# Prologue reshaped for batch 0: rotary embedding moved to the Vector engine, the current-key copy taken earlier, and the routing-weight transpose moved into the first window with its own ring slot

A Trainium2 kernel in raw Bass, reviewed for correctness before it was run.

## The reference

~~~python
import numpy as np
import jax
import jax.numpy as jnp
def _softmax(x, axis=-1):
    return jax.nn.softmax(x, axis=axis)
def _gelu(x):
    return jax.nn.gelu(x, approximate=True)
def _silu(x):
    return jax.nn.silu(x)
def _sigmoid(x):
    return jax.nn.sigmoid(x)
def _layernorm(x, axis=-1, eps=1e-05):
    m = jnp.mean(x, axis=axis, keepdims=True)
    v = jnp.var(x, axis=axis, keepdims=True)
    return (x - m) / jnp.sqrt(v + eps)
def _scatter_add(tgt, idx, src, axis=0):
    return tgt.at[idx].add(src)
def _segment_sum(src, seg, n):
    return jax.ops.segment_sum(src, seg, n)
kernel_name = 'mk_prb_d1_jaxref_r8_a1d580'
def setup_inputs(seed: int=0):
    np.random.seed(seed)
    _w = jnp.asarray
    def _L0_attn_setup():
        import jax, jax.numpy as jnp
        import numpy as np
        N_EMBED = 256
        N_HEAD = 16
        HEAD_DIM = N_EMBED // N_HEAD
        BATCH, SEQ = (2, 256)
        def _rotate_half(t):
            d = t.shape[-1] // 2
            x1, x2 = (t[..., :d], t[..., d:])
            return jnp.concatenate([-x2, x1], axis=-1)
        key = jax.random.key(seed)
        k1, k2, k3 = jax.random.split(key, 3)
        x = jax.random.normal(k1, (BATCH, SEQ, N_EMBED), dtype=jnp.float32)
        w_attn = jax.random.normal(k2, (N_EMBED, (N_HEAD + 2) * HEAD_DIM), dtype=jnp.float32) * N_EMBED ** (-0.5)
        w_out = jax.random.normal(k3, (N_EMBED, N_EMBED), dtype=jnp.float32) * N_EMBED ** (-0.5)
        return {'x': x, 'w_attn': w_attn, 'w_out': w_out}
    _L0_attn_in = _L0_attn_setup()
    def _L0_ffn_setup():
        import jax, jax.numpy as jnp
        import numpy as np
        TOP_K = 8
        NUM_EXPERTS = 32
        key = jax.random.key(seed)
        k1, k2, k3, k4, k5 = jax.random.split(key, 5)
        B, S, D, M, E = (4, 128, 256, 96, NUM_EXPERTS)
        return {'hidden_states': jax.random.normal(k1, (B, S, D), dtype=jnp.float32), 'gate_kernel': jax.random.normal(k2, (D, E), dtype=jnp.float32) * 0.02, 'gate_proj': jax.random.normal(k3, (E, D, M), dtype=jnp.float32) * 0.02, 'up_proj': jax.random.normal(k4, (E, D, M), dtype=jnp.float32) * 0.02, 'down_proj': jax.random.normal(k5, (E, M, D), dtype=jnp.float32) * 0.02}
    _L0_ffn_in = _L0_ffn_setup()
    _d = {'L0_attn_x': _L0_attn_in['x'], 'L0_attn_w_attn': _L0_attn_in['w_attn'], 'L0_attn_w_out': _L0_attn_in['w_out'], 'L0_ffn_gate_kernel': _L0_ffn_in['gate_kernel'], 'L0_ffn_gate_proj': _L0_ffn_in['gate_proj'], 'L0_ffn_up_proj': _L0_ffn_in['up_proj'], 'L0_ffn_down_proj': _L0_ffn_in['down_proj']}
    _x0 = _d['L0_attn_x']
    _d['L0_attn_x'] = jax.random.normal(jax.random.fold_in(jax.random.key(seed), 1), (4, 512, 256), dtype=_x0.dtype)
    del _x0
    return _d
def reference(L0_attn_x, L0_attn_w_attn, L0_attn_w_out, L0_ffn_gate_kernel, L0_ffn_gate_proj, L0_ffn_up_proj, L0_ffn_down_proj):
    def _L0_attn_ref(x, w_attn, w_out):
        import jax, jax.numpy as jnp
        import numpy as np
        N_EMBED = 256
        N_HEAD = 16
        HEAD_DIM = N_EMBED // N_HEAD
        BATCH, SEQ = (2, 256)
        def _rotate_half(t):
            d = t.shape[-1] // 2
            x1, x2 = (t[..., :d], t[..., d:])
            return jnp.concatenate([-x2, x1], axis=-1)
        B, T, E = x.shape
        H, hd = (N_HEAD, HEAD_DIM)
        qkv = x @ w_attn
        q = qkv[..., :H * hd].reshape(B, T, H, hd).transpose(0, 2, 1, 3)
        k = qkv[..., H * hd:(H + 1) * hd].reshape(B, T, 1, hd).transpose(0, 2, 1, 3)
        v = qkv[..., (H + 1) * hd:].reshape(B, T, 1, hd).transpose(0, 2, 1, 3)
        pos = 10000.0 ** ((-2.0 * jnp.arange(0, hd, 2, dtype=jnp.float32) - 1.0) / hd)
        angles = jnp.arange(T, dtype=jnp.float32)[:, None] * pos[None, :]
        rot = jnp.concatenate([angles, angles], axis=-1)
        cos, sin = (jnp.cos(rot), jnp.sin(rot))
        q = q * cos + _rotate_half(q) * sin
        k = k * cos + _rotate_half(k) * sin
        scores = jnp.matmul(q, jnp.swapaxes(k, -1, -2)) * hd ** (-0.5)
        attn = jax.nn.softmax(scores, axis=-1)
        out = jnp.matmul(attn, v)
        out = out.transpose(0, 2, 1, 3).reshape(B, T, E)
        return out @ w_out
    def _L0_ffn_ref(hidden_states, gate_kernel, gate_proj, up_proj, down_proj):
        import jax, jax.numpy as jnp
        import numpy as np
        TOP_K = 8
        NUM_EXPERTS = 32
        B, S, D = hidden_states.shape
        T = B * S
        x2d = hidden_states.reshape(T, D)
        router_logits = x2d @ gate_kernel
        routing_weights = jax.nn.softmax(router_logits, axis=-1)
        routing_weights, selected_experts = jax.lax.top_k(routing_weights, TOP_K)
        routing_weights = routing_weights / jnp.sum(routing_weights, axis=-1, keepdims=True)
        flat_experts = selected_experts.reshape(-1)
        sort_idx = jnp.argsort(flat_experts)
        token_rows = sort_idx // TOP_K
        sorted_inputs = jnp.take(x2d, token_rows, axis=0)
        group_sizes = jnp.bincount(flat_experts, length=NUM_EXPERTS).astype(jnp.int32)
        w0 = jax.lax.ragged_dot(sorted_inputs, gate_proj, group_sizes, preferred_element_type=jnp.float32)
        w1 = jax.lax.ragged_dot(sorted_inputs, up_proj, group_sizes, preferred_element_type=jnp.float32)
        inter = jax.nn.silu(w0) * w1
        expert_out = jax.lax.ragged_dot(inter, down_proj, group_sizes, preferred_element_type=jnp.float32)
        unsorted = jnp.take(expert_out, jnp.argsort(sort_idx), axis=0)
        per_token = unsorted.reshape(T, TOP_K, D)
        output = jnp.einsum('BKE,BK->BE', per_token.astype(jnp.float32), routing_weights.astype(jnp.float32))
        return output.reshape(B, S, D)
    x = L0_attn_x
    xn = _layernorm(x, axis=-1)
    x = x + _L0_attn_ref(xn, L0_attn_w_attn, L0_attn_w_out) + _L0_ffn_ref(xn, L0_ffn_gate_kernel, L0_ffn_gate_proj, L0_ffn_up_proj, L0_ffn_down_proj)
    return x
_drawn_inputs = setup_inputs
def setup_inputs(seed=0):
    import zlib
    import numpy as np
    out = dict(_drawn_inputs(seed))
    spreads = {}
    factors = {'L0_ffn_gate_kernel': 8.0,
     'L0_ffn_gate_proj': 8.0,
     'L0_ffn_up_proj': 8.0,
     'L0_ffn_down_proj': 8.0,
     'L0_attn_w_out': 2.686}
    for name, (base, spread) in spreads.items():
        noise = np.random.default_rng([zlib.crc32(name.encode()), seed]).standard_normal(out[name].shape)
        drawn = base * np.exp(spread * noise) if base else spread * noise
        out[name] = jnp.asarray(drawn.astype(out[name].dtype))
    for name, factor in factors.items():
        out[name] = (out[name] * factor).astype(out[name].dtype)
    return out
~~~

## The kernel before

This version passed the check below.

Parts that the change does not touch are left out, as marked.

~~~python
from contextlib import ExitStack
import numpy as np
import concourse.bass as bass
from concourse import mybir
F32 = mybir.dt.float32
F32R = mybir.dt.float32r
BF16 = mybir.dt.bfloat16
FP16 = mybir.dt.float16
ALU = mybir.AluOpType
ACT = mybir.ActivationFunctionType
AX = mybir.AxisListType
P = 128
NB, T, D = 4, 512, 256
BLK = T // P
DC = D // P
H, HD = 16, 16
HALF = HD // 2
NQK = (H + 1) * HD
NQKV = (H + 2) * HD
E, M, TOPK = 32, 96, 8
NPROJ = NQKV + E
HID = E * M
NCH = HID // P
GE = 4
GH = GE * M
GC = GH // P
NG = E // GE
HS = 64
KS = 3 * HD
KM = KS + 2
PAIRS = H // 2
VW = 32
SCALE = HD ** -0.5
EPS = 1e-5
RINGS = 3
RING_OFF = ("norm", "xn", "rope", "split", "route", "exp", "pv", "m", "div", "lo",
            "kS", "next")
def prologue_steps():
    steps = ["norm", "xn", "xT0", "lo.xT0", "xT1", "lo.xT1", "proj0", "proj1", "proj2", "proj3", "rope0", "rope1", "rope2", "split0",
             "kT", "kS", "qT0", "qT1"]
    steps += [f"S0.{s}" for s in range(2 * BLK)] + ["m0", "split1", "qT2", "route0"]
    steps += [f"S1.{s}" for s in range(2 * BLK)]
    steps.insert(steps.index("S1.5"), "qmT0")
    for n in (1, 2, 3):
        steps.insert(steps.index(f"S1.{2 * n}"), f"route{n}")
    return [(0, name) for name in steps + ["wT", "next"]]
PREPARE = {(0, 1): ["norm"], (0, 5): ["xn"], (0, 7): ["xT0"], (1, 0): ["lo.xT0"], (1, 3): ["xT1"], (1, 4): ["lo.xT1"],
           (2, 2): ["proj0"], (2, 5): ["proj1"], (2, 7): ["proj2"], (3, 1): ["proj3"], (3, 2): ["rope0"],
           (3, 5): ["rope1"], (4, 1): ["rope2"], (4, 3): ["route0"], (4, 5): ["route1", "split0"], (4, 7): ["route2"],
           (5, 1): ["kT"], (5, 2): ["route3"], (5, 7): ["kS"], (6, 3): ["wT"], (6, 6): ["split1"]}
FINISH = {(1, 6): ["oT0"], (1, 7): ["lo.oT0"], (2, 3): ["oT1"], (2, 4): ["lo.oT1"], (3, 3): ["out0"], (3, 6): ["out1"]}
def window_plan(first=False, last=False):
    def pair(u):
        return u // PAIRS, u % PAIRS
    slots = []
    for u in range(PAIRS):
        (ds, ps), (dq, pq), (dm, pm), (dp, pp), (dt, pt) = (pair(u + n) for n in (2, 3, 1, -1, -2))
        at = {0: [(0, "exp0"), (0, "exp1")], 1: [(dp, f"pv{pp}.0")], 2: [(dt, f"turn{pt}")],
              3: [(0, "exp2"), (0, "exp3"), (dt, f"div{pt}")], 4: [(dm, f"qmT{pm}")], 5: [(dp, f"pv{pp}.1")], 6: [(dq, f"qT{pq}")]}
        steps = []
        for n in range(2 * BLK):
            before = at.get(n, []) if n in (0, 3) else []
            if n == 0:
                before = [(dm, f"m{pm}")] + before
            steps += before + [(ds, f"S{ps}.{n}")] + ([] if before else at.get(n, []))
            steps += [(1, name) for name in PREPARE.get((u, n), [])]
            steps += [(-1, name) for name in FINISH.get((u, n), [])]
        if u == PAIRS - 1:
            steps.append((1, "next"))
        slots.append([(ahead, name) for ahead, name in steps
                      if not (first and ahead < 0) and not (last and ahead > 0)])
    return slots
def on_ring(name):
    return not name.startswith(RING_OFF)
def ring_order(steps, banks=None):
    order, uses = {}, [0] * RINGS
    for place, step in enumerate(st for st in steps if on_ring(st[1])):
        bank = banks[step][0] if banks else place % RINGS
        order[step] = bank, uses[bank], place
        uses[bank] += 1
    return order, uses
PROLOGUE = prologue_steps()
EPILOGUE = ["turn6 pv7.0 pv7.1 div6", "turn7 div7", "oT0 lo.oT0", "oT1 lo.oT1", "out0", "out1"]
EPILOGUE = [[(-1, name) for name in names.split()] for names in EPILOGUE]
FIRST_PLAN, PLAN, LAST_PLAN = window_plan(first=True), window_plan(), window_plan(last=True)
ORDER0, USES0 = ring_order(PROLOGUE)
ORDER, USES = ring_order(sum(PLAN, []))
FIRST_ORDER, FIRST_USES = ring_order(sum(FIRST_PLAN, []), ORDER)
LAST_ORDER, LAST_USES = ring_order(sum(LAST_PLAN, []))
END_ORDER, END_USES = ring_order(sum(EPILOGUE, []), {step: (RINGS - 1,) for step in sum(EPILOGUE, [])})
USED0 = [USES0[i] + FIRST_USES[i] - USES[i] for i in range(RINGS)]
ALL_USES = [USED0[i] + USES[i] * (NB - 1) + LAST_USES[i] + END_USES[i] for i in range(RINGS)]
def program(nc, x, w_attn, w_out, gate_kernel, gate_proj, up_proj, down_proj, cos, sin, ident, sel, out):
    down_rows = down_proj.rearrange("e m d -> (e m) d")
    xT_dram = nc.dram_tensor("xT_spill", (NB, P, 2 * DC * T), F32, kind="Internal").ap()
    acc_dram = nc.dram_tensor("acc_spill", (NB, P, BLK * D), F32, kind="Internal").ap()
    with ExitStack() as ctx:
        def sb(name, shape, dt=F32, where=ctx):
            return where.enter_context(nc.sbuf_tensor(name, shape, dt))
        def psum(name, shape):
            return ctx.enter_context(nc.psum_tensor(name, shape, F32))
        def sems(names):
            return [ctx.enter_context(nc.semaphore(name)) for name in names.split()]
        identf = sb("identf", [P, P])
        identb = sb("identb", [P, P], BF16)
# ... lines 106 to 112 left out
        ph1 = ExitStack()
        cs = sb("cs", [P, 2, BLK, HD], where=ph1)
        wa_hi, wa_lo = (sb(n, [P, DC, NPROJ], F32R, ph1) for n in ("wa_hi", "wa_lo"))
        xs = sb("xs", [P, BLK, D], where=ph1)
# ... lines 117 to 189 left out
        PRO = (ORDER0, lambda bank: 0, 0)
# ... lines 191 to 201 left out
        def ring_use(win, ahead, name):
# ... lines 203 to 206 left out
            raise KeyError(name)
        def ring_wait(eng, which, win, ahead, names, but=None):
            latest = {}
            for name in sorted(names.split(), key=lambda name: next(
# ... lines 211 to 213 left out
            for bank, n in latest.items():
                if bank != but:
                    eng.wait_ge(which[bank], n + 1)
        def windows(eng, step):
            def window(b, plan):
                for u, steps in enumerate(plan):
                    for ahead, name in steps:
                        step(win_at(b), b, u, b + ahead, ahead, name)
            for ahead, name in PROLOGUE:
                step((PRO,), 0, None, 0, ahead, name)
            window(0, FIRST_PLAN)
            with eng.Fori(1, NB - 1) as b:
                window(b, PLAN)
            window(NB - 1, LAST_PLAN)
        def epilogue(step, c):
            if c < len(EPILOGUE):
                for ahead, name in EPILOGUE[c]:
                    step(win_at(NB), NB, None, NB + ahead, ahead, name)
        def chunks(b, n):
            return max(NCH * b + n, 0) if isinstance(b, int) else NCH * b + n
        def wait_apart(eng, semaphore, value):
            eng.wait_ge(semaphore, value)
            eng.sem_inc(waited_apart, 1)
        groups = [("g", g) for g in range(NG)]
        for g in range(NG):
            groups += [("u", g), ("d", g)]
        order = {key: n for n, key in enumerate(groups)}
        def group_at(n):
            kind, g = groups[n]
            raw = stage[:, n % 3, :].rearrange("p (r d) -> p r d", r=GC if kind == "d" else DC)
            if kind == "g":
                return [raw] + [w[:, :, g * GH:(g + 1) * GH] for w in (g_hi, g_lo)]
            return [raw] + [(up_w if kind == "u" else down_w)(g, part) for part in range(2)]
        def rotated(half):
            heads = slice(half * H // 2, (half + 1) * H // 2)
            return rot_c[:].rearrange("p b (h d) -> p b h d", d=HD)[:, :, heads, :], qa[:, :, heads, :]
        block = ctx.enter_context(nc.Block())
        @block.sync
        def _(sp):
            def tok(a, b):
                return a[bass.ds(b, 1), :, :].rearrange("o (b p) d -> p (o b) d", p=P)
            def row(a, b):
                return a[bass.ds(b, 1), :, :].rearrange("o p n -> p (o n)")
            def load_x(j):
                sp.wait_ge(xn_done, BLK * j)
                sp.dma_start(xs[:], tok(x, j)).then_inc(x_in, 16)
            def load_group(n):
                kind, g = groups[n]
                if n >= 3:
                    sp.wait_ge(lo_done, n - 2)
                slot = stage[:, n % 3, :]
                if kind == "d":
                    to = slot.rearrange("p (r d) -> p r d", r=GC)
                    rows = down_rows[g * GH:(g + 1) * GH, :].rearrange("(r p) d -> p r d", p=P)
                    sp.dma_start(to[:, 0:2, :], rows[:, 0:2, :]).then_inc(stage_in[n % 3], 16)
                    sp.dma_start(to[:, 2:GC, :], rows[:, 2:GC, :]).then_inc(stage_in[n % 3], 16)
                else:
                    w = gate_proj if kind == "g" else up_proj
                    for c in range(DC):
                        sp.dma_start(slot[:, c * GH:(c + 1) * GH].rearrange("p (e m) -> p e m", e=GE),
                                     w[g * GE:(g + 1) * GE, c * P:(c + 1) * P, :].rearrange("e p m -> p e m")
                                     ).then_inc(stage_in[n % 3], 16)
            def load_residual(i):
                sp.wait_ge(acc_out, 16 * i)
                sp.dma_start(acc[:], tok(x, i)).then_inc(acc_in, 16)
            def flat(xT):
                return xT.rearrange("p a c t -> p (a c t)").bitcast(F32)
            def spill_xT(win, j, ahead):
                ring_wait(sp, ring_taken, win, ahead, "xT0 xT1")
                if isinstance(j, int) and j == 0:
                    sp.dma_start(flat(xT2[:, 0]), flat(xT)).then_inc(xT_out, 16)
                else:
                    sp.dma_start(row(xT_dram, j), flat(xT)).then_inc(xT_out, 16)
            def spill_acc(i):
                ring_wait(sp, ring_taken, win_at(i + 1), -1, "out0 out1")
                sp.dma_start(row(acc_dram, i), acc[:].rearrange("p b d -> p (b d)")).then_inc(acc_out, 16)
            sp.dma_start(xs[:], tok(x, 0)).then_inc(x_in, 16)
            sp.dma_start(w_raw[:, :, 0:NQKV], w_attn.rearrange("(c p) n -> p c n", p=P)).then_inc(w_in, 16)
            sp.dma_start(w_raw[:, :, NQKV:NPROJ], gate_kernel.rearrange("(c p) n -> p c n", p=P)).then_inc(w_in, 16)
            sp.dma_start(identf[:], ident).then_inc(consts_in, 16)
            sp.dma_start(cs[:, 0, :, :], cos).then_inc(consts_in, 16)
            sp.dma_start(cs[:, 1, :, :], sin).then_inc(consts_in, 16)
            sp.dma_start(w_raw[:, :, NPROJ:NPROJ + D], w_out.rearrange("(c p) n -> p c n", p=P)).then_inc(w_in, 16)
            sp.dma_start(sel_sb[:], sel).then_inc(consts_in, 16)
# ... lines 298 to 335 left out
                load_group(n)
            spill_acc(NB - 1)
            for n in range(NG + 8, NG + 10):
                load_group(n)
            sp.wait_ge(acc_out, 16 * NB)
            sp.dma_start(acc2[:].rearrange("p b d -> p (b d)"), row(acc_dram, 0)).then_inc(acc2_in, 16)
            for n in range(NG + 10, len(groups)):
                load_group(n)
            with sp.Fori(0, NB - 2) as b:
                load_batch(b + 2)
                store(b)
                load_acc(b + 1)
            store(NB - 2)
            load_acc(NB - 1)
            store(NB - 1)
            sp.wait_ge(out_done, 32 * NB)
        @block.gpsimd
        def _(pool):
            nc.gpsimd.memset(mhalf[:], -0.5).then_inc(fixed, 1)
            nc.gpsimd.memset(qa[:].rearrange("p b h s -> p (b h) s")[:, :, KS:HS], 0.0).then_inc(fixed, 1)
            kav = ka[:].rearrange("p b t s -> p (b t) s")
            nc.gpsimd.memset(kav[:, :, KS:KM], 1.0).then_inc(fixed, 1)
            nc.gpsimd.memset(kav[:, :, KM:HS], 0.0).then_inc(fixed, 1)
            nc.gpsimd.memset(v_new[:, :, HD:HD + 1], 1.0).then_inc(fixed, 1)
            nc.gpsimd.memset(kT_new[:].bitcast(F32), 0.0).then_inc(fixed, 1)
            nc.gpsimd.memset(kT_cur[:].bitcast(F32), 0.0).then_inc(fixed, 1)
            nc.gpsimd.memset(v_new[:, :, HD + 1:VW], 0.0).then_inc(fixed, 1)
            rc, rs = (t[:].rearrange("p b (h d) -> p b h d", d=HD) for t in (rot_c, rot_s))
            xv = qkv[:, :, 0:NQK].rearrange("p b (h d) -> p b h d", d=HD)
            k_both = rc[:, :, H, :].unsqueeze(2).to_broadcast([P, BLK, 2, HD])
            def table(which, lo, hi):
                return cs[:, which, :, lo:hi].unsqueeze(2).to_broadcast([P, BLK, H + 1, hi - lo])
            def step(win, b, u, j, ahead, name):
                if name == "norm":
                    wait_apart(pool, mv_done, BLK * j + BLK)
                    nc.gpsimd.tensor_scalar(veps[:], mv[:, :, 1], EPS, None, ALU.add).then_inc(veps_done, 1)
                    pool.wait_ge(veps_done, j + 1)
                    pool.wait_ge(xn_done, BLK * j)
                    nc.gpsimd.tensor_tensor(rstd[:], veps[:], mhalf[:], ALU.pow).then_inc(rstd_done, 1)
                    if u is None:
                        split_wa()
                elif name == "rope0":
                    ring_wait(pool, ring_taken, win, ahead, "proj0 proj1 proj2 proj3")
                    pool.wait_ge(qhi_done, 4 * j)
                    pool.wait_ge(qa_done, 2 * j)
                    nc.gpsimd.tensor_tensor(rc, xv, table(0, 0, HD), ALU.mult).then_inc(rotc_done, 1)
                elif name == "rope1":
                    nc.gpsimd.tensor_tensor(rs[:, :, :, 0:HALF], xv[:, :, :, HALF:HD], table(1, 0, HALF),
                                            ALU.mult).then_inc(rots_done, 1)
                    nc.gpsimd.tensor_tensor(rs[:, :, :, HALF:HD], xv[:, :, :, 0:HALF], table(1, HALF, HD),
                                            ALU.mult).then_inc(rots_done, 1)
                elif name == "rope2":
                    pool.wait_ge(rotc_done, j + 1)
                    pool.wait_ge(rots_done, 2 * j + 2)
                    nc.gpsimd.tensor_tensor(rot_c[:], rot_c[:], rot_s[:], ALU.add).then_inc(rot_done, 1)
                elif name == "split0" or name == "split1":
                    half = int(name[5:])
                    if half == 0:
                        wait_apart(pool, rot_done, j + 1)
                        nc.gpsimd.tensor_copy(ka[:, :, :, 0:HD].bitcast(F32R), k_both).then_inc(khi_done, 1)
                        nc.gpsimd.tensor_copy(ka[:, :, :, 2 * HD:3 * HD].bitcast(F32R), k_both).then_inc(khi_done, 1)
                        pool.wait_ge(khi_done, 2 * j + 2)
                        nc.gpsimd.tensor_tensor(ka[:, :, :, HD:2 * HD].bitcast(F32R), k_both, ka[:, :, :, 0:HD],
                                                ALU.subtract).then_inc(ka_done, 1)
                    q, parts = rotated(half)
                    pool.wait_ge(qhi_done, 4 * j + 2 * half + 2)
                    nc.gpsimd.tensor_tensor(parts[:, :, :, 2 * HD:3 * HD].bitcast(F32R), q, parts[:, :, :, 0:HD],
                                            ALU.subtract).then_inc(qa_done, 1)
                    if half and u is None:
                        split_wo()
                elif name.startswith("m"):
                    p = int(name[1:])
                    latest = {}
                    for n in range(2 * BLK):
                        bank, k = ring_use(win, ahead, f"S{p}.{n}")
                        latest[bank] = k
                    m_hi, m_lo = qa[:, :, 2 * p:2 * p + 2, KS], qa[:, :, 2 * p:2 * p + 2, KS + 1]
                    for bank, k in latest.items():
                        pool.wait_ge(ring_taken[bank], k + 1)
                    pool.sem_inc(waited_apart, 1)
                    nc.gpsimd.tensor_copy(m_hi.bitcast(F32R), nmax[:, p % 2, :, :]).then_inc(mhi_done, 1)
                    pool.wait_ge(mhi_done, PAIRS * j + p + 1)
                    nc.gpsimd.tensor_tensor(m_lo.bitcast(F32R), nmax[:, p % 2, :, :], m_hi,
                                            ALU.subtract).then_inc(m_done, 1)
                elif name.startswith("div"):
                    p = int(name[3:])
                    pool.wait_ge(orec_done, PAIRS * j + p + 1)
                    nc.gpsimd.tensor_tensor(o_tok[:, :, 2 * p * HD:2 * (p + 1) * HD].rearrange("p b (h d) -> p b h d", h=2),
                                            ov[:, p % 2, :, :, 0:HD],
                                            orec[:, p % 2, :, :].unsqueeze(3).to_broadcast([P, BLK, 2, HD]),
                                            ALU.mult).then_inc(norm_done, 1)
                elif name == "route3":
                    wait_apart(pool, wgt_done, j + 1)
                    nc.gpsimd.tensor_copy(w3[:, :, 0:E], wgt[:]).then_inc(w3a_done, 1)
                    pool.wait_ge(w3a_done, j + 1)
                    nc.gpsimd.tensor_tensor(ex[:], wgt[:], w3[:, :, 0:E], ALU.subtract).then_inc(w3r_done, 1)
                    wait_apart(pool, w3r_done, j + 1)
                    nc.gpsimd.tensor_copy(w3[:, :, E:2 * E], ex[:]).then_inc(w3b_done, 1)
                    pool.wait_ge(w3b_done, j + 1)
                    nc.gpsimd.tensor_tensor(w3[:, :, 2 * E:3 * E], ex[:], w3[:, :, E:2 * E], ALU.subtract).then_inc(w3_done, 1)
                elif name == "exp3" and isinstance(b, int) and b == 0:
                    split_group(u)
                elif name in ("exp1", "exp3") and isinstance(b, int) and (b, u) == (NB - 1, PAIRS - 1):
                    split_group(NG + (name == "exp3"))
            def split_group(n):
                raw, hi, lo = group_at(n)
                pool.wait_ge(hi_done, n + 1)
                nc.gpsimd.tensor_tensor(lo, raw, hi.bitcast(F32), ALU.subtract).then_inc(lo_done, 1)
            def split_wa():
                pool.wait_ge(wa_hi_done, 1)
                nc.gpsimd.tensor_tensor(wa_lo[:], w_raw[:, :, 0:NPROJ], wa_hi[:].bitcast(F32), ALU.subtract).then_inc(wa_split, 1)
            def split_wo():
                pool.wait_ge(wo_hi_done, 1)
                nc.gpsimd.tensor_tensor(wo_lo[:], w_raw[:, :, NPROJ:NPROJ + D], wo_hi[:].bitcast(F32), ALU.subtract).then_inc(wo_split, 1)
            windows(pool, step)
            def hidden_lo(b, c):
# ... lines 452 to 464 left out
        def _(act):
            def take(win, ahead, name, dst, src=None):
                bank, n = ring_use(win, ahead, name)
                act.wait_ge(ring_full[bank], n + 1)
                nc.scalar.activation(dst, ring[bank][:] if src is None else src(ring[bank]), ACT.Copy
                                     ).then_inc(ring_taken[bank], 1)
            def step(win, b, u, j, ahead, name):
                if name.startswith("xT"):
                    c = int(name[2:])
# ... lines 474 to 477 left out
                elif name.startswith("proj"):
                    k = int(name[4:])
                    if k == 0:
                        act.wait_ge(rot_done, j)
                        act.wait_ge(lsub_done, j)
                        act.wait_ge(v_done, j)
                    take(win, ahead, name, qkv[:, k, :], lambda bank: bank[:, 0:NPROJ])
                elif name == "rope0":
                    ring_wait(act, ring_taken, win, ahead, "proj0 proj1 proj2 proj3")
                    act.wait_ge(v_cur_done, j)
                    act.wait_ge(fixed, 8)
                    nc.scalar.activation(v_new[:, :, 0:HD], qkv[:, :, NQK:NQKV], ACT.Copy).then_inc(v_done, 1)
                elif name.startswith("split"):
                    half = int(name[5:])
                    q, parts = rotated(half)
                    act.wait_ge(rot_done, j + 1)
                    if ahead:
                        ring_wait(act, ring_full, win, 0, f"qmT{(half + 1) * PAIRS // 2 - 1}")
                    for k in range(2):
                        nc.scalar.activation(parts[:, :, :, k * HD:(k + 1) * HD].bitcast(F32R), q, ACT.Copy
# ... lines 498 to 524 left out
                elif name.startswith("oT"):
                    ring_wait(act, ring_full, win, ahead, name)
                    nc.scalar.activation(oT[:, 0, int(name[2:]), :], ring[ring_use(win, ahead, name)[0]][:], ACT.Copy
                                         ).then_inc(oThi_done, 1)
            def exp(b, u, kb):
                n = BLK * u + kb
                act.wait_ge(sT_full, BLK * PAIRS * b + n + 1)
                if kb == 0:
                    act.wait_ge(pv_full, max(u - 1, 0) if isinstance(b, int) and b == 0 else
                                PAIRS * b + u - 1)
                nc.scalar.activation(probs[:, u % 2, kb, :, :], sT[n % 2][:], ACT.Exp, scale=SCALE).then_inc(exp_done, 1)
# ... lines 536 to 539 left out
            def split_group(n):
                raw, hi, lo = group_at(n)
                act.wait_ge(stage_in[n % 3], 32 * (n // 3 + 1))
                nc.scalar.activation(hi, raw, ACT.Copy).then_inc(hi_done, 1)
            act.wait_ge(consts_in, 64)
            act.wait_ge(w_in, 48)
# ... lines 546 to 579 left out
        def _(dve):
            def step(win, b, u, j, ahead, name):
                if name == "norm":
                    dve.wait_ge(x_in, 16 * j + 16)
                    for k in range(BLK):
                        nc.vector.bn_stats(bn[:, k, :], xs[:, k, :]).then_inc(bn_done, 1)
                    dve.wait_ge(xn_done, BLK * j)
                    wait_apart(dve, bn_done, BLK * j + BLK)
                    for k in range(BLK):
                        nc.vector.bn_aggr(mv[:, k, :], bn[:, k, :]).then_inc(mv_done, 1)
                elif name == "xn":
                    dve.wait_ge(rstd_done, j + 1)
                    for k in range(BLK):
                        nc.vector.tensor_scalar(xn[:, k, :], xs[:, k, :], mv[:, k, 0:1], rstd[:, k:k + 1],
                                                ALU.subtract, ALU.mult).then_inc(xn_done, 1)
                elif name.startswith("lo.xT"):
                    c, bank = int(name[5:]), ring_use(win, ahead, name[3:])[0]
                    dve.wait_ge(xThi_done, DC * j + c + 1)
                    nc.vector.tensor_tensor(xT[:, 1, c, :], ring[bank][:], xT[:, 0, c, :].bitcast(F32),
                                            ALU.subtract).then_inc(ring_taken[bank], 1)
                elif name == "route0":
                    logits = qkv[:, :, NQKV:NPROJ]
                    ring_wait(dve, ring_taken, win, ahead, "proj0 proj1 proj2 proj3")
                    dve.wait_ge(w3_done, j)
                    nc.vector.tensor_reduce(lmax[:], logits, AX.X, ALU.max).then_inc(lmax_done, 1)
                    dve.wait_ge(lmax_done, j + 1)
                    nc.vector.tensor_tensor(ex[:], logits, lmax[:].unsqueeze(2).to_broadcast([P, BLK, E]),
                                            ALU.subtract).then_inc(lsub_done, 1)
                elif name == "route1":
                    wait_apart(dve, ex_done, j + 1)
                    for k in range(BLK):
                        nc.vector.max(top8[:, k, :], ex[:, k, :]).then_inc(top8_done, 1)
                elif name == "route2":
                    wait_apart(dve, top8_done, BLK * j + BLK)
                    for k in range(BLK):
                        nc.vector.match_replace(out=rest[:, k, :], in_to_replace=top8[:, k, :], in_values=ex[:, k, :],
                                                imm_value=-1.0).then_inc(rest_done, 1)
                    nc.vector.tensor_reduce(nsum[:], top8[:], AX.X, ALU.add, negate=True).then_inc(nsum_done, 1)
                elif name == "route3":
                    dve.wait_ge(nsum_done, j + 1)
                    nc.vector.reciprocal(nrec[:], nsum[:]).then_inc(nrec_done, 1)
                    dve.wait_ge(rest_done, BLK * j + BLK)
                    nc.vector.scalar_tensor_tensor(out=wgt[:], in0=rest[:], scalar=0.0, in1=ex[:], op0=ALU.max,
# ... lines 623 to 625 left out
                    nc.vector.tensor_tensor(wgt[:], wgt[:], nrec[:].unsqueeze(2).to_broadcast([P, BLK, E]),
                                            ALU.mult).then_inc(wgt_done, 1)
                elif name.startswith("S"):
                    p, s = map(int, name[1:].split("."))
                    bank, n = ring_use(win, ahead, name)
                    if s == 0 and not (isinstance(j, int) and PAIRS * j + p < 2):
                        dve.wait_ge(m_done, PAIRS * j + p - 1)
                    dve.wait_ge(ring_full[bank], n + 1)
                    nc.vector.tensor_reduce(nmax[:, p % 2, s // 2, s % 2:s % 2 + 1], ring[bank][:], AX.X, ALU.max,
                                            negate=True).then_inc(ring_taken[bank], 1)
                elif name.startswith("turn"):
                    p = int(name[4:])
                    bank, n = ring_use(win, ahead, name)
                    if not (isinstance(j, int) and PAIRS * j + p < 2):
                        dve.wait_ge(norm_done, PAIRS * j + p - 1)
                    dve.wait_ge(ring_full[bank], n + 1)
                    sums = ring[bank][:].rearrange("p (b k h v) -> p b h v k", b=BLK, k=2, h=2)
                    for h in range(2):
                        last = nc.vector.tensor_reduce(ov[:, p % 2, :, h, :], sums[:, :, h, 0:HD + 1, :], AX.X, ALU.add)
                        if h == 0:
                            last.then_inc(ov_done, 1)
                    last.then_inc(ring_taken[bank], 1)
                elif name.startswith("div"):
                    p = int(name[3:])
                    dve.wait_ge(ov_done, PAIRS * j + p + 1)
                    ring_wait(dve, ring_taken, win, ahead, f"turn{p}")
                    nc.vector.reciprocal(orec[:, p % 2, :, :], ov[:, p % 2, :, :, HD]).then_inc(orec_done, 1)
                elif name.startswith("lo.oT"):
                    k, bank = int(name[5:]), ring_use(win, ahead, name[3:])[0]
                    dve.wait_ge(oThi_done, DC * j + k + 1)
                    nc.vector.tensor_tensor(oT[:, 1, k, :], ring[bank][:], oT[:, 0, k, :].bitcast(F32),
                                            ALU.subtract).then_inc(ring_taken[bank], 1)
                elif name.startswith("out"):
                    k, bank = int(name[3:]), ring_use(win, ahead, name)[0]
                    if k == 0:
                        dve.wait_ge(acc_in, 16 * j + 16)
                    ring_wait(dve, ring_full, win, ahead, name)
                    at = slice(2 * k, 2 * k + 2)
                    nc.vector.tensor_tensor(acc[:, at, :], ring[bank][:].rearrange("p (b d) -> p b d", b=2), acc[:, at, :],
                                            ALU.add).then_inc(ring_taken[bank], 1)
                elif name == "kS":
                    ring_wait(dve, ring_taken, win, ahead, "kT")
                    if isinstance(j, int) and j == 0:
                        dve.wait_ge(fixed, 8)
                    for h in range(2):
                        rows = slice(HS * h, HS * h + KS)
                        nc.vector.tensor_copy(kT_new[rows, h, :], kT_next[rows, :].bitcast(F32)).then_inc(kT_new_done, 1)
                elif name == "next":
                    if u is not None:
                        dve.wait_ge(sT_full, BLK * PAIRS * j)
                    for h in range(2):
                        rows = slice(HS * h, HS * h + HS)
                        nc.vector.tensor_copy(kT_cur[rows, h, :], kT_next[rows, :].bitcast(F32)).then_inc(kT_cur_done, 1)
            windows(dve, step)
            def hidden(b, c):
                dve.wait_ge(silu_done, chunks(b, c + 1))
                dve.wait_ge(up_full, chunks(b, c + 1))
                dve.wait_ge(hlo_done, chunks(b, c - 1))
                nc.vector.tensor_tensor(hid[:, c % 2, :], up_ps[c % 2], act_g[:, c % 2, :], ALU.mult).then_inc(gu_done, 1)
                dve.wait_ge(gu_done, chunks(b, c + 1))
                dve.wait_ge(wps_full, chunks(b, c + 1))
                nc.vector.tensor_tensor(hid[:, c % 2, :], hid[:, c % 2, :], wgt_ps[:], ALU.mult).then_inc(hid_done, 1)
            def take_sums(b):
                dve.wait_ge(down_used, NCH * b + NCH)
                nc.vector.tensor_copy(dT[:, 1, :], down_ps[:, 1, :]).then_inc(dT_done, 1)
            def add(b, half):
                if half == 0:
                    dve.wait_ge(acc2_in, 16 * b + 16)
                dve.wait_ge(turn_full, 2 * b + half + 1)
                at = slice(2 * half, 2 * half + 2)
                nc.vector.tensor_tensor(acc2[:, at, :], acc2[:, at, :],
                                        turn_ps[:].rearrange("p (b d) -> p b d", b=2), ALU.add).then_inc(turn_taken, 1)
            for c in range(NCH):
                epilogue(step, c)
                hidden(0, c)
            with dve.Fori(1, NB) as b:
# ... lines 702 to 711 left out
        def _(pe):
            def three(dst, stat_hi, stat_lo, mov_hi, mov_lo, first, last):
                pe.matmul(dst, stat_hi, mov_hi, start=first, stop=False)
                pe.matmul(dst, stat_hi, mov_lo, start=False, stop=False)
                return pe.matmul(dst, stat_lo, mov_hi, start=False, stop=last)
            def step(win, b, u, j, ahead, name):
                if not on_ring(name):
                    if name.startswith("exp"):
# ... lines 720 to 725 left out
                if not (isinstance(n, int) and n == 0):
                    pe.wait_ge(ring_taken[use], n)
                if name.startswith("xT"):
                    c = int(name[2:])
# ... lines 730 to 734 left out
                elif name.startswith("proj"):
                    k = int(name[4:])
                    if k == 0:
                        ring_wait(pe, ring_taken, win, ahead, "xT0 xT1", but=use)
                    if isinstance(j, int) and j == 0:
                        pe.wait_ge(wa_split, 1)
# ... lines 741 to 774 left out
                elif name.startswith("out"):
                    half = int(name[3:])
                    if half == 0:
                        pe.wait_ge(wo_split, 1)
                        ring_wait(pe, ring_taken, win, ahead, "oT0 oT1", but=use)
                    for k in range(2):
                        at = slice((2 * half + k) * P, (2 * half + k + 1) * P)
# ... lines 782 to 784 left out
                else:
                    p, s = map(int, name[1:].split("."))
                    qb = s // 2
                    if s == 0:
                        ring_wait(pe, ring_taken, win, ahead, f"qT{p}", but=use)
                        if p == 0:
                            pe.wait_ge(kT_new_done, 2 * j + 2)
                    mm = pe.matmul(bank[:], qT[:, p % 2, qb * P:(qb + 1) * P], kT_new[:, s % 2, :], start=True, stop=True)
                mm.then_inc(ring_full[use], 1)
            def scores(win, b, u, kb):
                n = BLK * u + kb
                if kb == 0:
                    ring_wait(pe, ring_taken, win, 0, f"qmT{u}")
                    if u == 0:
                        pe.wait_ge(kT_cur_done, 2 * b + 2)
# ... lines 800 to 825 left out
            def chunk(b, c):
                first = isinstance(b, int)
                g, at, at_g = c // GC, slice(c * P, (c + 1) * P), slice(c % GC * P, (c % GC + 1) * P)
                if first and c < 2:
                    pe.wait_ge(ring_taken[c], ALL_USES[c])
                pe.wait_ge(silu_done, chunks(b, c - 1))
                project(b, c, lambda dc: g_hi[:, dc, at], lambda dc: g_lo[:, dc, at], gate_ps[c % 2][:]
# ... lines 833 to 865 left out
            for c in range(NCH):
                epilogue(step, c)
                chunk(0, c)
                if c >= 2:
                    down(0, c - 2, loaded=False)
            pe.wait_ge(ring_taken[RINGS - 1], ALL_USES[RINGS - 1])
            with pe.Fori(1, NB) as b:
                pe.wait_ge(xT2_in, 16 * b)
# ... lines 874 to 887 left out
_INS = ["L0_attn_x", "L0_attn_w_attn", "L0_attn_w_out", "L0_ffn_gate_kernel", "L0_ffn_gate_proj", "L0_ffn_up_proj",
        "L0_ffn_down_proj"]
def _constants():
# ... lines 891 to 895 left out
    return {
# ... lines 897 to 899 left out
        "sel": np.tile(np.repeat(np.eye(E, dtype=np.float16), M, axis=1), (3, 1)),
    }
def kernel(**inputs):
# ... lines 903 to 909 left out
    for name, a in {**given, **_constants()}.items():
        arrays[f"in_{name}_dram"] = a
        args.append(nc.dram_tensor(f"in_{name}_dram", a.shape, _mybir.dt.from_np(a.dtype), kind="ExternalInput").ap())
    out = nc.dram_tensor("out_0_dram", (NB, T, D), _mybir.dt.float32, kind="ExternalOutput").ap()
# ... lines 914 to 917 left out
~~~

## The change

The prologue for batch 0 has nothing to overlap with, so its critical path should be shortened. The rotary multiply and add for batch 0 run on the Vector engine instead of the slower GpSimd, through helpers that both engines share. The copy into `kT_cur` follows `kS` directly, so the first scores need not wait for the whole prologue. The `wT` transpose of batch 0 is not needed until the expert phase, so it becomes a step of the first window, and `ring_order` gives a bank to a step that the steady plan lacks.

~~~diff
--- before.py
+++ after.py
@@ -36,15 +36,15 @@
 RING_OFF = ("norm", "xn", "rope", "split", "route", "exp", "pv", "m", "div", "lo",
             "kS", "next")
 def prologue_steps():
     steps = ["norm", "xn", "xT0", "lo.xT0", "xT1", "lo.xT1", "proj0", "proj1", "proj2", "proj3", "rope0", "rope1", "rope2", "split0",
-             "kT", "kS", "qT0", "qT1"]
+             "kT", "kS", "next", "qT0", "qT1"]
     steps += [f"S0.{s}" for s in range(2 * BLK)] + ["m0", "split1", "qT2", "route0"]
     steps += [f"S1.{s}" for s in range(2 * BLK)]
     steps.insert(steps.index("S1.5"), "qmT0")
     for n in (1, 2, 3):
         steps.insert(steps.index(f"S1.{2 * n}"), f"route{n}")
-    return [(0, name) for name in steps + ["wT", "next"]]
+    return [(0, name) for name in steps]
 PREPARE = {(0, 1): ["norm"], (0, 5): ["xn"], (0, 7): ["xT0"], (1, 0): ["lo.xT0"], (1, 3): ["xT1"], (1, 4): ["lo.xT1"],
            (2, 2): ["proj0"], (2, 5): ["proj1"], (2, 7): ["proj2"], (3, 1): ["proj3"], (3, 2): ["rope0"],
            (3, 5): ["rope1"], (4, 1): ["rope2"], (4, 3): ["route0"], (4, 5): ["route1", "split0"], (4, 7): ["route2"],
            (5, 1): ["kT"], (5, 2): ["route3"], (5, 7): ["kS"], (6, 3): ["wT"], (6, 6): ["split1"]}
@@ -66,17 +66,21 @@
             steps += [(1, name) for name in PREPARE.get((u, n), [])]
             steps += [(-1, name) for name in FINISH.get((u, n), [])]
         if u == PAIRS - 1:
             steps.append((1, "next"))
+        if first and u == 1:
+            steps.append((0, "wT"))
         slots.append([(ahead, name) for ahead, name in steps
                       if not (first and ahead < 0) and not (last and ahead > 0)])
     return slots
 def on_ring(name):
     return not name.startswith(RING_OFF)
 def ring_order(steps, banks=None):
     order, uses = {}, [0] * RINGS
     for place, step in enumerate(st for st in steps if on_ring(st[1])):
-        bank = banks[step][0] if banks else place % RINGS
+        bank = place % RINGS
+        if banks and step in banks:
+            bank = banks[step][0]
         order[step] = bank, uses[bank], place
         uses[bank] += 1
     return order, uses
 PROLOGUE = prologue_steps()
@@ -246,8 +250,18 @@
             return [raw] + [(up_w if kind == "u" else down_w)(g, part) for part in range(2)]
         def rotated(half):
             heads = slice(half * H // 2, (half + 1) * H // 2)
             return rot_c[:].rearrange("p b (h d) -> p b h d", d=HD)[:, :, heads, :], qa[:, :, heads, :]
+        rc, rs = (t[:].rearrange("p b (h d) -> p b h d", d=HD) for t in (rot_c, rot_s))
+        xv = qkv[:, :, 0:NQK].rearrange("p b (h d) -> p b h d", d=HD)
+        k_both = rc[:, :, H, :].unsqueeze(2).to_broadcast([P, BLK, 2, HD])
+        def table(which, lo, hi):
+            return cs[:, which, :, lo:hi].unsqueeze(2).to_broadcast([P, BLK, H + 1, hi - lo])
+        def rotate_by_cos(eng):
+            eng.tensor_tensor(rc, xv, table(0, 0, HD), ALU.mult).then_inc(rotc_done, 1)
+        def rotate_by_sin(eng):
+            eng.tensor_tensor(rs[:, :, :, 0:HALF], xv[:, :, :, HALF:HD], table(1, 0, HALF), ALU.mult).then_inc(rots_done, 1)
+            eng.tensor_tensor(rs[:, :, :, HALF:HD], xv[:, :, :, 0:HALF], table(1, HALF, HD), ALU.mult).then_inc(rots_done, 1)
         block = ctx.enter_context(nc.Block())
         @block.sync
         def _(sp):
             def tok(a, b):
@@ -359,13 +373,8 @@
             nc.gpsimd.memset(v_new[:, :, HD:HD + 1], 1.0).then_inc(fixed, 1)
             nc.gpsimd.memset(kT_new[:].bitcast(F32), 0.0).then_inc(fixed, 1)
             nc.gpsimd.memset(kT_cur[:].bitcast(F32), 0.0).then_inc(fixed, 1)
             nc.gpsimd.memset(v_new[:, :, HD + 1:VW], 0.0).then_inc(fixed, 1)
-            rc, rs = (t[:].rearrange("p b (h d) -> p b h d", d=HD) for t in (rot_c, rot_s))
-            xv = qkv[:, :, 0:NQK].rearrange("p b (h d) -> p b h d", d=HD)
-            k_both = rc[:, :, H, :].unsqueeze(2).to_broadcast([P, BLK, 2, HD])
-            def table(which, lo, hi):
-                return cs[:, which, :, lo:hi].unsqueeze(2).to_broadcast([P, BLK, H + 1, hi - lo])
             def step(win, b, u, j, ahead, name):
                 if name == "norm":
                     wait_apart(pool, mv_done, BLK * j + BLK)
                     nc.gpsimd.tensor_scalar(veps[:], mv[:, :, 1], EPS, None, ALU.add).then_inc(veps_done, 1)
@@ -373,18 +382,17 @@
                     pool.wait_ge(xn_done, BLK * j)
                     nc.gpsimd.tensor_tensor(rstd[:], veps[:], mhalf[:], ALU.pow).then_inc(rstd_done, 1)
                     if u is None:
                         split_wa()
+                elif name.startswith("rope") and u is None:
+                    pass
                 elif name == "rope0":
                     ring_wait(pool, ring_taken, win, ahead, "proj0 proj1 proj2 proj3")
                     pool.wait_ge(qhi_done, 4 * j)
                     pool.wait_ge(qa_done, 2 * j)
-                    nc.gpsimd.tensor_tensor(rc, xv, table(0, 0, HD), ALU.mult).then_inc(rotc_done, 1)
+                    rotate_by_cos(nc.gpsimd)
                 elif name == "rope1":
-                    nc.gpsimd.tensor_tensor(rs[:, :, :, 0:HALF], xv[:, :, :, HALF:HD], table(1, 0, HALF),
-                                            ALU.mult).then_inc(rots_done, 1)
-                    nc.gpsimd.tensor_tensor(rs[:, :, :, HALF:HD], xv[:, :, :, 0:HALF], table(1, HALF, HD),
-                                            ALU.mult).then_inc(rots_done, 1)
+                    rotate_by_sin(nc.gpsimd)
                 elif name == "rope2":
                     pool.wait_ge(rotc_done, j + 1)
                     pool.wait_ge(rots_done, 2 * j + 2)
                     nc.gpsimd.tensor_tensor(rot_c[:], rot_c[:], rot_s[:], ALU.add).then_inc(rot_done, 1)
@@ -662,8 +670,15 @@
                     ring_wait(dve, ring_full, win, ahead, name)
                     at = slice(2 * k, 2 * k + 2)
                     nc.vector.tensor_tensor(acc[:, at, :], ring[bank][:].rearrange("p (b d) -> p b d", b=2), acc[:, at, :],
                                             ALU.add).then_inc(ring_taken[bank], 1)
+                elif name == "rope0" and u is None:
+                    ring_wait(dve, ring_taken, win, ahead, "proj0 proj1 proj2 proj3")
+                    rotate_by_cos(nc.vector)
+                    rotate_by_sin(nc.vector)
+                    dve.wait_ge(rotc_done, 1)
+                    dve.wait_ge(rots_done, 2)
+                    nc.vector.tensor_tensor(rot_c[:], rot_c[:], rot_s[:], ALU.add).then_inc(rot_done, 1)
                 elif name == "kS":
                     ring_wait(dve, ring_taken, win, ahead, "kT")
                     if isinstance(j, int) and j == 0:
                         dve.wait_ge(fixed, 8)
~~~

## The check

The check is the build for the chip, then a run in the instruction-level simulator with its race detector on. The run must end, and the outputs must be finite and agree with the reference within bounds. The ways it can end:

A. it passes
B. a data race: two accesses to the same memory (SBUF, PSUM or DRAM) that nothing orders, a PSUM bank conflict among them
C. a semaphore race: a wait that different increments can meet, or an increment or clear that is not ordered with a wait and can change what the wait sees
D. deadlock or hang: instructions wait on each other for ever, whether the build finds the cycle, the simulator stops, or the run times out
E. NaN or inf turns up in an output or on the way
F. wrong values: finite, but they differ from the reference by more than the check allows
G. a read of memory that was never written or still holds another tile's data, or an access out of bounds
H. the build refuses the kernel: no space, an operand or instruction that the hardware rules do not allow, or a check of the builder such as low-precision accumulation
I. the chip stops the program with an error

## The review, before the run

**Ring accounting.** This is the riskiest area.
- The prologue now has 27 ring steps, `xT0` to `S1.7`, so `USES0` is 9 per bank.
- `(0, "wT")` is absent from `ORDER`, so `bank = place % RINGS` applies. Slot 0 of the first plan holds 11 ring steps and slot 1 holds 11 before `wT`. Its place is therefore 22 and its bank is 1.
- Its neighbours keep their steady banks. `qT4` is steady place 22, bank 1. `S3.7` is place 24, bank 0. `S4.0` is place 25, bank 1.
- So `wT` and `S4.0` use bank 1 back to back. This costs a stall but closes no cycle. PE waits for the take of `wT`, and that take comes before `exp0` of slot 2 in program order. `wT` itself needs `w3_done`, which the prologue's `route3` gives.

The loop windows look back with `USED0 = USES0 + FIRST_USES - USES`. This is exact for any step after the last difference between the first and steady plans. Dropped steps end at `out1`, at (3, 6), and `wT` is added at the end of slot 1. What the next window visibly looks up (`qmT0`, the early `qT`, `S1.*`) is later than both. `ALL_USES` sums the prologue, the first window, NB-2 loop windows, the last window and the epilogue, so PE's final waits include the added use. The key `(0, "wT")` is now only in `FIRST_ORDER`, and no visible code asks `PRO` for it.

**`w3` reuse.** Pool rewrites `w3` for batch 1 at (5, 2) after `wait_apart(pool, wgt_done, j + 1)`. DVE signals that after taking `S4.0`. PE wrote `S4.0` only after the take of `wT` in the same bank. The read and the rewrite are ordered.

**Rotary on DVE.**
- `qkv`: the wait on `proj0..3` becomes `ring_taken` >= 2 on each bank. That covers ACT's four evacuations, and `route0` uses the same wait.
- `cs`: ACT executes `act.wait_ge(consts_in, 64)`, which is four DMAs of 16. The later `ring_taken` increments carry that order to DVE, as they did to Pool.
- The in-place add waits `rotc_done` >= 1 and `rots_done` >= 2. The three multiplies give 1 and 2.
- `rot_done` reaches 1 once. ACT's split, Pool's split and `proj0` of batch 1 wait on it.
- Pool's batch 1 waits need `rotc_done` >= 2 and `rots_done` >= 4, which are DVE's 1 and 2 plus Pool's own. Pool cannot increment early, because it passed `wait_apart(pool, rot_done, 1)` first. No wait can be met by the wrong increments.
- Pool overwrites `rot_c` and `rot_s` for batch 1 after `rot_done`, `qhi_done` >= 4 and `qa_done` >= 2. ACT overwrites `qkv` after `rot_done` >= 1.

Pool's prologue skips all three rope names. DVE acts only on `rope0` with `u is None`. Neither engine duplicates or loses an increment.

**Operands.** The shapes are those Pool already ran: partition plus three free dims, fp32, all SBUF, all at partition 0. The Trainium skill's page on VectorE scalar operands lists tensor_tensor as three 3-D patterns, which fits if the partition dim is not counted, as the existing Pool instructions suggest. `rc` and `xv` keep their definitions, one scope further out.

**`next` moved.** It follows `kS` on DVE. That step has waited for the take of `kT` and for `fixed` >= 8, and there are exactly eight memsets, `kT_cur` among them. `kT_cur_done` still reaches 2 before the first `scores`. With `u is None` it needs no `sT_full`.

**Progress.** The chain is DVE rope, then Pool `ka`, PE `kT`, the take, and DVE `kS` and `next`. DVE's wait on proj needs its own earlier `lo.xT` steps, ACT, PE and Pool's `split_wa`. There is no cycle.

**Numerics.** The same fp32 products and sum are formed, and no new buffer is read before it is written.

**Least trust.** The PE and ACT bodies of `wT`, and ACT's handling of `next` if it has any, are out of view. They could depend on being in the prologue. `j` is still the integer 0 for `wT`. ACT's `rope0` waits `v_cur_done` >= j, and `pv7` of the previous batch still needs its V in slot 0. Both suggest that in the windows the V copy is not tied to `next`.

Chances: A 0.90, B 0.03, C 0.01, D 0.02, E 0.00, F 0.02, G 0.01, H 0.01, I 0.00.

Forecast: A

## The result

The version passed the check.

## Which parts matter

Each of these was run through the same check:

- the change without its part at lines 40 to 40 (from `"kT", "kS", "qT0", "qT1"]`) of the kernel before: deadlocked ("DeadlockException: Deadlock detected! / simulate(): machine quiescent with 19 timeline(s) still parked — deadlock: /   core 0 I-2071: parked on SemWait { wait: SyncWait { sync_type: semaphore, id: 117, ant_name: Some("ring_full0"), wait_mode: sem_ge_imm, wait_value: Some(10), wait_reg: None }, receive_overhead_ns: 7 }")
- the change without its part at lines 381 to 666 (from `nc.gpsimd.tensor_tensor(rc, xv, table(0, 0, HD), ALU.mult).then_inc(ro`) of the kernel before: deadlocked ("DeadlockException: Deadlock detected! / simulate(): machine quiescent with 15 timeline(s) still parked — deadlock: /   core 0 I-2000: parked on SemWait { wait: SyncWait { sync_type: semaphore, id: 120, ant_name: Some("ring_taken0"), wait_mode: sem_ge_imm, wait_value: Some(3), wait_reg: None }, receive_overhead_ns: 11 }")

## Why

The change moves three things. In the printed lines each move keeps one producer for each count that is waited for, and the check passed with the race detector on.

**Rotary on the Vector engine.** In the prologue Pool now runs `elif name.startswith("rope") and u is None: pass`. DVE runs `elif name == "rope0" and u is None:`.
- DVE's three multiplies raise `rotc_done` to 1 and `rots_done` to 2. The waits `dve.wait_ge(rotc_done, 1)` and `dve.wait_ge(rots_done, 2)` then guard the in-place add.
- Pool's batch 1 `rope2` needs 2 and 4. That is DVE's 1 and 2 plus Pool's own, and Pool reaches it only after `wait_apart(pool, rot_done, j + 1)` in the prologue's `split0`.
- The inputs are ordered by `ring_wait` on `proj0 proj1 proj2 proj3`, which comes to 2 on each of the three banks.

The second partial run shows how one half fails without the other. With the DVE block and the helper calls left out, but Pool's `pass` kept, nobody makes batch 0's `rot_done`. The run stopped with a wait on `ring_taken0` for 3.

Counted over the prologue, bank 0 holds `xT0`, `proj1` and `kT`, so 3 is the take of `kT`. The message names no engine, but DVE's `kS` waits for that value. In code order Pool sits at `split0`, before its first remaining `rope2` in slot 4 of the first window, and waits for `rot_done` 1. By the listing, `ka` therefore stays unmade, so `kT` and `kS` do not follow. PE's wait before `kT` is in a left-out line.

**`next` after `kS`.** The first window's `scores` at slot 0 waits `pe.wait_ge(kT_cur_done, 2 * b + 2)`, which is 2. The prologue's `next` supplies both increments, and it needs no `sT_full` because `u is None`.

The first partial run removed it from the step list while the old one at the end stayed dropped. It deadlocked on `ring_full0` for 10. The prologue fills bank 0 nine times, so 10 is the first window's first use of it, `S2.0`.

In PE's plan `exp0` and `exp1` stand before `S2.0`. The next source of `kT_cur_done` is DVE's `next` at the end of slot 7. That step comes after DVE's reduction of `S2.0` and behind `dve.wait_ge(sT_full, BLK * PAIRS * j)`, which is 32. By this reading PE waits at `exp0` for a DVE step that lies beyond the point where DVE waits for PE.

**`wT` in the first window.** The steady plan has `wT` with ahead 1 but lacks `(0, "wT")`. `if banks and step in banks` leaves it the default `place % RINGS`; the old indexing would have raised a `KeyError` (not run).
- Slot 0 of the first plan, and slot 1 before `wT`, hold 11 ring steps each, so `wT` has place 22 and bank 1.
- `FIRST_USES` counts it, so `USED0` and `ALL_USES` move with it.
- PE's general wait `pe.wait_ge(ring_taken[use], n)` holds `S4.0`, the next user of bank 1, until `wT` has been taken.
- Pool rewrites `w3` for batch 1 after DVE's `wgt_done`, and DVE signals that after its take of `S4.0`.

**Not settled.** No run isolates the move of `wT` or its bank. The PE and consumer lines of `wT` are not printed. Only the first parked wait of each deadlock is shown, so the chains above are read from the code.

## On a chip

DVE `tensor_tensor` with both inputs in SBUF contends with GpSimd instructions that read SBUF (Trainium skill, SBUF page). The semaphores shown, not timing, order the data. No chip run is shown, and no timing either.

## The review in hindsight

The forecast was right. The deciding step was the check that the two branches on `u is None` fit together: "Neither engine duplicates or loses an increment." The second partial run shows that the DVE half is needed, because taking it away alone deadlocks; that nothing is raised twice rests on the code and the pass of the whole version.

The line "`kT_cur_done` still reaches 2 before the first `scores`" was equally decisive. Removing the moved `next` leaves that count unmet and also deadlocks.

The bank arithmetic for `wT`, place 22 and bank 1 with `S4.0` next in that bank, agrees with a recount of the plans. The statement that the take of `wT` comes before `exp0` of slot 2 rests on its place in the plan, since its taker is not printed. The review did name those hidden bodies as the place of least trust. The two partial runs do not test that place on its own; only the pass of the whole version covers it.

## What to carry to other kernels

When work moves from one engine to another for a single trip, check the removal and the addition as a pair: every increment the old engine made must be made exactly once by the new one. The removal alone can stall waits on several engines, as the run without the Vector block shows; the addition alone (not run) would raise the same counts twice. When a step leaves the end of a prologue, find the first wait on its semaphore and make sure the increments it needs still precede it; a later increment from the loop may itself depend on that waiter.
